# Late expert tiles processed in pairs: regrouped row loads, twelve weight slots, two tiles per PSUM bank, and per-pair semaphore counts

A Trainium2 kernel in raw Bass, reviewed for correctness before it was run.

## The reference

~~~python
import numpy as np
import jax
import jax.numpy as jnp
def _softmax(x, axis=-1):
    return jax.nn.softmax(x, axis=axis)
def _gelu(x):
    return jax.nn.gelu(x, approximate=True)
def _silu(x):
    return jax.nn.silu(x)
def _sigmoid(x):
    return jax.nn.sigmoid(x)
def _layernorm(x, axis=-1, eps=1e-05):
    m = jnp.mean(x, axis=axis, keepdims=True)
    v = jnp.var(x, axis=axis, keepdims=True)
    return (x - m) / jnp.sqrt(v + eps)
def _scatter_add(tgt, idx, src, axis=0):
    return tgt.at[idx].add(src)
def _segment_sum(src, seg, n):
    return jax.ops.segment_sum(src, seg, n)
kernel_name = 'mk_seq_postln_d1_jaxref_r8_bd0da1'
def setup_inputs(seed: int=0):
    np.random.seed(seed)
    _w = jnp.asarray
    def _L0_attn_setup():
        import jax, jax.numpy as jnp
        import numpy as np
        B, T, D, H = (4, 256, 128, 16)
        HD = D // H
        EPS = 1e-05
        NEG = 10000000000.0
        key = jax.random.key(seed)
        k1, k2, k3 = jax.random.split(key, 3)
        return {'target': jax.random.normal(k1, (B, T, D), dtype=jnp.float32), 'w_qkv': jax.random.normal(k2, (D, 3 * D), dtype=jnp.float32) * 0.02, 'w_proj': jax.random.normal(k3, (D, D), dtype=jnp.float32) * (0.02 / np.sqrt(24.0)), 'b_proj': jnp.zeros((D,), dtype=jnp.float32), 'ln_gamma': jnp.ones((D,), dtype=jnp.float32), 'ln_beta': jnp.zeros((D,), dtype=jnp.float32)}
    _L0_attn_in = _L0_attn_setup()
    def _L0_ffn_setup():
        import jax, jax.numpy as jnp
        import numpy as np
        B, S, D, E, F = (2, 128, 128, 14, 256)
        key = jax.random.key(seed)
        k0, k1, k2, k3 = jax.random.split(key, 4)
        h = jax.random.normal(k0, (B, S, D), jnp.float32)
        gate_w = jax.random.normal(k1, (E, D), jnp.float32) * 0.02
        w1 = jax.random.normal(k2, (E, D, F), jnp.float32) * (1.0 / np.sqrt(D).astype(np.float32))
        b1 = jnp.zeros((E, F), jnp.float32)
        w2 = jax.random.normal(k3, (E, F, D), jnp.float32) * (1.0 / np.sqrt(F).astype(np.float32))
        b2 = jnp.zeros((E, D), jnp.float32)
        return {'h': h, 'gate_w': gate_w, 'w1': w1, 'b1': b1, 'w2': w2, 'b2': b2}
    _L0_ffn_in = _L0_ffn_setup()
    _d = {'L0_attn_target': _L0_attn_in['target'], 'L0_attn_w_qkv': _L0_attn_in['w_qkv'], 'L0_attn_w_proj': _L0_attn_in['w_proj'], 'L0_attn_b_proj': _L0_attn_in['b_proj'], 'L0_attn_ln_gamma': _L0_attn_in['ln_gamma'], 'L0_attn_ln_beta': _L0_attn_in['ln_beta'], 'L0_ffn_gate_w': _L0_ffn_in['gate_w'], 'L0_ffn_w1': _L0_ffn_in['w1'], 'L0_ffn_b1': _L0_ffn_in['b1'], 'L0_ffn_w2': _L0_ffn_in['w2'], 'L0_ffn_b2': _L0_ffn_in['b2']}
    _x0 = _d['L0_attn_target']
    _d['L0_attn_target'] = jax.random.normal(jax.random.fold_in(jax.random.key(seed), 1), (16, 256, 128), dtype=_x0.dtype)
    del _x0
    return _d
def reference(L0_attn_target, L0_attn_w_qkv, L0_attn_w_proj, L0_attn_b_proj, L0_attn_ln_gamma, L0_attn_ln_beta, L0_ffn_gate_w, L0_ffn_w1, L0_ffn_b1, L0_ffn_w2, L0_ffn_b2):
    def _L0_attn_ref(target, w_qkv, w_proj, b_proj, ln_gamma, ln_beta):
        import jax, jax.numpy as jnp
        import numpy as np
        B, T, D, H = (4, 256, 128, 16)
        HD = D // H
        EPS = 1e-05
        NEG = 10000000000.0
        b, t, d = target.shape
        resid = target
        qkv = target @ w_qkv
        q, k, v = jnp.split(qkv, 3, axis=-1)
        q = q.reshape(b, t, H, HD).transpose(0, 2, 1, 3)
        k = k.reshape(b, t, H, HD).transpose(0, 2, 1, 3)
        v = v.reshape(b, t, H, HD).transpose(0, 2, 1, 3)
        scores = jnp.einsum('bhqd,bhkd->bhqk', q, k) * (1.0 / np.sqrt(HD))
        causal = (jnp.arange(t)[:, None] >= jnp.arange(t)[None, :]).astype(scores.dtype)
        scores = scores * causal - (1.0 - causal) * NEG
        attn = jax.nn.softmax(scores, axis=-1)
        out = jnp.einsum('bhqk,bhkd->bhqd', attn, v)
        out = out.transpose(0, 2, 1, 3).reshape(b, t, d)
        proj = out @ w_proj + b_proj
        x = proj + resid
        mu = jnp.mean(x, axis=-1, keepdims=True)
        var = jnp.var(x, axis=-1, keepdims=True)
        return (x - mu) * jax.lax.rsqrt(var + EPS) * ln_gamma + ln_beta
    def _L0_ffn_ref(h, gate_w, w1, b1, w2, b2):
        import jax, jax.numpy as jnp
        import numpy as np
        B, S, D, E, F = (2, 128, 128, 14, 256)
        Bb, Ss, Dd = h.shape
        x = h.reshape(Bb * Ss, Dd)
        logits = x @ gate_w.T
        probs = jax.nn.softmax(logits, axis=-1)
        top2_p, top2_i = jax.lax.top_k(probs, 2)
        w = top2_p / jnp.maximum(top2_p.sum(-1, keepdims=True), 1e-10)
        hh = jnp.einsum('nd,edf->nef', x, w1) + b1
        hh = jax.nn.gelu(hh, approximate=False)
        all_out = jnp.einsum('nef,efd->ned', hh, w2) + b2
        n = jnp.arange(x.shape[0])
        out0 = all_out[n, top2_i[:, 0]]
        out1 = all_out[n, top2_i[:, 1]]
        moe_out = w[:, 0:1] * out0 + w[:, 1:2] * out1
        result = jnp.clip(x + moe_out, -100.0, 100.0).reshape(Bb, Ss, Dd)
        return result
    x = L0_attn_target
    x = _layernorm(x + _L0_attn_ref(x, L0_attn_w_qkv, L0_attn_w_proj, L0_attn_b_proj, L0_attn_ln_gamma, L0_attn_ln_beta), axis=-1)
    x = _layernorm(x + _L0_ffn_ref(x, L0_ffn_gate_w, L0_ffn_w1, L0_ffn_b1, L0_ffn_w2, L0_ffn_b2), axis=-1)
    return x
_drawn_inputs = setup_inputs
def setup_inputs(seed=0):
    import zlib
    import numpy as np
    out = dict(_drawn_inputs(seed))
    spreads = {'L0_attn_b_proj': (0.0, 0.1),
     'L0_attn_ln_gamma': (1.0, 0.2),
     'L0_attn_ln_beta': (0.0, 0.1),
     'L0_ffn_b1': (0.0, 0.349),
     'L0_ffn_b2': (0.0, 0.1)}
    factors = {'L0_attn_w_qkv': 8.0, 'L0_attn_w_proj': 8.0}
    for name, (base, spread) in spreads.items():
        noise = np.random.default_rng([zlib.crc32(name.encode()), seed]).standard_normal(out[name].shape)
        drawn = base * np.exp(spread * noise) if base else spread * noise
        out[name] = jnp.asarray(drawn.astype(out[name].dtype))
    for name, factor in factors.items():
        out[name] = (out[name] * factor).astype(out[name].dtype)
    return out
~~~

## The kernel before

This version passed the check below.

Parts that the change does not touch are left out, as marked.

~~~python
from contextlib import ExitStack
import concourse.bass as bass
from concourse import mybir
F32 = mybir.dt.float32
BF16 = mybir.dt.bfloat16
U32 = mybir.dt.uint32
I32 = mybir.dt.int32
U8 = mybir.dt.uint8
ALU = mybir.AluOpType
ACT = mybir.ActivationFunctionType
X = mybir.AxisListType.X
P = 128
H = 16
EPS = 1e-5
NEG = -1e30
def after(eng, sem, count):
    if not isinstance(count, int) or count > 0:
        eng.wait_ge(sem, count)
def transformer_layer(nc, x, w_qkv, w_proj, b_proj, ln_gamma, ln_beta, gate_w, w1, b1, w2, b2, out):
    B, T, D = x.shape
    E, _, F = w1.shape
    HD = D // H
    SCALE = float(HD) ** -0.5
    TT = T // P
    NT = B * TT
    FC = F // P
    NP = H // 2
    TILE = P // 2
    SHIFT = 6
    R = 4
    assert D == P and T == 2 * P and H * HD == P
    N = B * T
    REGION = N + P
    ROW = D + 1
    XR = 6
    TILES = 2 * N // P + E - 1
    G1 = 11
    K1 = 30
    K2 = TILES - K1
    LISTED = -(-K2 // XR) * XR
    WORDS1, WORDS = K1 // XR, (K1 + LISTED) // XR
    assert K1 % XR == 0 and K1 <= LISTED <= P and (2 * G1 * T - E * (P - 1)) > (K1 - 1) * P
    GROUPS = (1, 1, 2, 2, 3, 3) + (4,) * 8 + (3,)
    assert sum(GROUPS) == K2
    PIECES = 8
    PIECE = P // PIECES
    assert E * PIECES <= P
    HR = 3
    YR = 10
    EXPERT_BITS = 4
    assert E <= 1 << EXPERT_BITS and EXPERT_BITS * XR <= 24
    assert 17 * (E - 1) < 1 << 8 and REGION // P == 33
    assert REGION % P == 0
    BLOCK_BYTES = P * ROW * 4
# ... lines 55 to 58 left out
    sorted_rows = nc.dram_tensor("sorted_rows", (E * REGION + P, ROW), F32, kind="Internal").ap()
    results = nc.dram_tensor("results", (2 * N, D), F32, kind="Internal").ap()
    x_tiles = x.rearrange("b (i p) d -> b p i d", p=P)
    out_chunks = out.rearrange("(c b) (i p) d -> c p (b i) d", b=2, p=P)
    with ExitStack() as ctx:
        def sb(name, shape, dt=F32):
            return ctx.enter_context(nc.sbuf_tensor(name, shape, dt))
        def ps(name, shape, dt=F32):
            return ctx.enter_context(nc.psum_tensor(name, shape, dt))
        def sem(name):
            return ctx.enter_context(nc.semaphore(name))
# ... lines 70 to 102 left out
        QUADS = H // 4
        VQ = 4 * 32 + 16
        V_SIZE = R * TT * QUADS * VQ
# ... lines 106 to 179 left out
        CH = 2 * TT
        STEPS = 5
        NCH = NT // CH
        diff = sb("diff", [P, NT])
        exp2 = sb("exp2", [P, NT])
        esum = sb("esum", [P, NT])
        wgt = sb("wgt", [P, NT, 2])
        tile_rows = sb("tile_rows", [P, XR + YR, ROW])
        rows = tile_rows[:, 0:XR]
        y_rows = tile_rows[:, XR:XR + YR]
        pad = flat[:, part_at:part_at + PIECE * ROW].rearrange("p (j d) -> p j d", d=ROW)
        assert part_at + PIECE * ROW <= 2 * NT * P + 512
        rows_t = sb("rows_t", [P, HR, P])
        assert XR % 2 == 0 and XR // 2 * SIZE <= (R - 1) * NP * T // 2
        expert_now = [half[:, :, :, :].rearrange("p r h q -> p (r h q)").bitcast(F32)[:, q * SIZE:q * SIZE + SIZE]
                      for half in (q_stack, k_stack) for q in range(XR // 2)]
        hT = sb("hT", [P, HR, FC, P])
        got = [stack[:, :, :, :].rearrange("p r h q -> p (r h q)").bitcast(F32)[:, 0:NT * D].rearrange(
            "p (i d) -> p i d", d=D) for stack in (q_stack, k_stack)]
        late = probs[:, :, :].rearrange("p n q -> p (n q)")
        late_rows = late[:, 0:K2 * ROW].rearrange("p (n c) -> p n c", c=ROW)
        def rows_of(s):
            return rows[:, s % XR] if s < K1 else late_rows[:, s - K1]
        OUT = 4
        clipped = late[:, 0:2 * CH * D].rearrange("p (c i d) -> p c i d", c=2, d=D)
        fin = late[:, 2 * CH * D:(2 + OUT) * CH * D].rearrange("p (c i d) -> p c i d", c=OUT, d=D)
# ... lines 206 to 214 left out
        S = [ps(f"S{i}", [P, 1024]) for i in range(2)]
        M_both = ps("M", [P, 1024])
        M = [M_both[:, 512 * i:512 * i + 512] for i in range(2)]
        maxima_of = (S[1], S[1], M_both, S[1], M_both, S[1])
        O = ps("O", [P, 512])
        G = ps("G", [P, 512])
# ... lines 221 to 224 left out
        def projected(t):
            return prepared(t)[1]
        top_i = M[0][:, T + TT * E:T + TT * E + TT * 8].bitcast(U32).rearrange("p (i k) -> p i k", i=TT)
        def turned(s):
            return S[1][:, 0:P] if s < K1 else (G, O)[s % 2][:, 0:P]
        def hidden_of(s, f):
            return S[0][:, s % 2 * 512 + f * P:s % 2 * 512 + f * P + P] if s < K1 else hidden[s % 2 * FC + f]
        def second(s):
            return (S[1][:, 512:512 + D], M[1][:, 0:D])[s % 2] if s < K1 else M[s % 2][:, 0:D]
        hidden = [S[i // FC][:, (i % FC) * 512:(i % FC) * 512 + P] for i in range(2 * FC)]
        wqk_in = sem("wqk_in")
        weights_in = sem("weights_in")
        experts_in = sem("experts_in")
        consts = sem("consts")
        masks = sem("masks")
        folded = sem("folded")
        ordered = sem("ordered")
        consts_v = sem("consts_v")
        warmed = sem("warmed")
# ... lines 244 to 348 left out
        FIRST = B + 3
# ... lines 350 to 355 left out
        AFTER = 6 + NP * (B + 5 - FIRST)
        def early_tile(step):
            def is_tile(n):
                return 0 <= n < K1
            def at(s):
                step(s, s % XR, s // XR, is_tile)
            return at
        def run(eng, body):
            for t in range(B + 6):
                body(t, t % R, t // R)
        def run_tiles(eng, body):
            def is_tile(n):
                return K1 <= n < TILES
            for s in range(K1, TILES + 5):
                body(s, s % XR, s // XR, is_tile)
        def x3(c, i):
            return x2_all[:, 2 * c + i // TT, (i % TT) * D:(i % TT) * D + D]
        def run_chunks(eng, *stages):
            def body(c, half):
                for lag, stage in stages:
                    if 0 <= c - lag < NCH:
                        stage(c - lag, (half - lag) % 2)
            for c in range(NCH + 4):
                body(c, c % 2)
        M_UNITS = [(1, 0, 2), (1, 2, 2), (0, 0, 4), (1, 4, 2), (1, 6, 2), (0, 4, 4)]
        NM = len(M_UNITS)
# ... lines 382 to 388 left out
        SELECTED = (3, 4, 5, 6)
        LAST_SELECTED = B - 3
# ... lines 391 to 400 left out
        def stack_count(t):
            return 16 * 14 * (t // R + 1)
        def wait_apart(eng, sem, count, *more):
            if not isinstance(count, int):
                count = eng.to_reg(count)
# ... lines 406 to 427 left out
        def _(sp):
# ... lines 429 to 504 left out
            for i in range(R):
                sp.wait_ge(scattered[i], 16 * 2 * TT * len(range(i, G1, R)))
            for s in range(K1):
                at = bytes_of(s)
                after(sp, rows_turned, s - XR + 1)
                after(sp, ids_copied, s - XR + 1)
                load_rows(s, at).then_inc(rows_in[s % XR], 16)
            sp.wait_ge(iotas, 6)
            sp.dma_start(sorted_rows[bass.ds(E * REGION, P)], pad[:, 0]).then_inc(padded, 16)
            sp.wait_ge(words_done, 4)
            for i in range(R):
                sp.wait_ge(scattered[i], 16 * 2 * TT * len(range(i, B, R)))
            sp.wait_ge(padded, 16)
            sp.wait_ge(pieces_sent, 16)
            sp.wait_ge(pv_done, 4 * B)
            for g, tiles_in in enumerate(GROUPS):
                if g >= XR:
                    sp.wait_ge(rows_turned, K1 + sum(GROUPS[:g - XR + 1]))
                for n in range(sum(GROUPS[:g]), sum(GROUPS[:g]) + tiles_in):
                    load_rows(K1 + n, bytes_of(K1 + n)).then_inc(rows_in[g % XR], 16)
            for q in range(YR):
                sp.wait_ge(sent[q], 16 * len(range(q, TILES, YR)))
            by_chunk = results.rearrange("(k p c i) d -> c k p i d", k=2, p=P, i=CH)
            for c in range(NCH):
                if c >= 2:
                    sp.wait_ge(got_in[c - 2], 32)
                if c == 0:
# ... lines 532 to 535 left out
                else:
                    for k in range(2):
                        sp.dma_start(got[k][:, bass.ts(c, CH)], by_chunk[c, k]).then_inc(got_in[c], 16)
            def store(c, half):
                if c < NCH - 1:
# ... lines 541 to 545 left out
            for i in range(OUT):
                sp.wait_ge(out_sent[i], 16 * len(range(i, NCH, OUT)))
        @block.gpsimd
        def _(pool):
            pool.memset(ident[:, :], 0.0).then_inc(consts, 1)
            pool.memset(minus_half[:, :], -0.5).then_inc(consts, 1)
            pool.wait_ge(consts, 2)
            pool.affine_select(out=ident[:, :], in_=ident[:, :], compare_op=ALU.not_equal, fill=1.0, base=0,
                               pattern=[[-1, P]], channel_multiplier=1).then_inc(consts, 1)
            pool.wait_ge(consts, 3)
            pool.tensor_copy(ident_bf[:, :], ident[:, :]).then_inc(consts, 1)
            pool.memset(zeroed(k_stack[:, 0]), 0).then_inc(keys_zeroed[0], 1)
            pool.memset(shift_ones[:, :], 1.0).then_inc(shift_consts, 1)
            pool.memset(zeros_bf[:, :], 0.0).then_inc(shift_consts, 1)
# ... lines 560 to 568 left out
            def zero_keys(some):
                for i in some:
                    pool.memset(zeroed(k_stack[:, i]), 0).then_inc(keys_zeroed[i], 1)
            def more_constants():
                pool.memset(v_heads[:, :, :, HD:32], 0.0).then_inc(consts_p, 1)
# ... lines 574 to 577 left out
                pool.iota(place[:, :, :, :].rearrange("p b i k -> p (b i) k"), pattern=[[1, NT], [N, 2]], base=0,
                          channel_multiplier=NT).then_inc(iotas, 1)
                pool.iota(tile_no_i[:, :], pattern=[[0, 1]], base=0, channel_multiplier=1).then_inc(iotas, 1)
                pool.wait_ge(iotas, 3)
                pool.affine_select(out=earlier[:, :], in_=earlier[:, :], compare_op=ALU.is_gt, fill=0.0, base=0,
                                   pattern=[[1, P]], channel_multiplier=-1).then_inc(iotas, 1)
            folded_masks()
            zero_keys([1])
            def send(s, q, turn, is_tile):
                if is_tile(s - 5):
                    slot = (s - 5) % YR
                    pool.wait_ge(y_biased, s - 4)
                    ids = y_rows[:, slot, D:ROW] if s - 5 < K1 else rows_of(s - 5)[:, D:ROW]
                    pool.indirect_dma_start(results, bass.IndirectOffsetOnAxis(ap=ids.bitcast(U32), axis=0),
                                            y_rows[:, slot, 0:D], None, bounds_check=2 * N - 1, oob_is_err=False).then_inc(sent[slot], 16)
            def body(t, r, lap):
                for u in range(NP):
                    if u == 4 and on(t - 5):
                        pool.wait_ge(stats2_done, 2 * TT * (t - 4))
                        pool.tensor_scalar(var_eps2[:, :], moments2[:, :, 1], EPS, None, ALU.add).then_inc(var2_done, 1)
                        pool.tensor_scalar(neg_mean2[:, :], moments2[:, :, 0], -1.0, None, ALU.mult).then_inc(var2_done, 1)
                        pool.wait_ge(var2_done, 2 * (t - 4))
                        pool.tensor_tensor(rstd2[:, :], var_eps2[:, :], minus_half[:, 0:TT], ALU.pow).then_inc(rstd2_done, 1)
                        pool.wait_ge(rstd2_done, t - 4)
                        pool.tensor_tensor(centre2[:, :], neg_mean2[:, :], rstd2[:, :], ALU.mult).then_inc(centred2, 1)
                    s, n = s_unit(t, u)
                    if on(s) and n in selected(s):
                        pool.wait_ge(exp_done, NP * s + n + 1)
                        for at in (0, T):
                            diag = probs[:, n, :].rearrange("p (a q) -> p a q", a=2)[:, :, at:at + P]
# ... lines 608 to 626 left out
                    for n in scatters(t, u) if on(t - 6) else ():
# ... lines 628 to 632 left out
                        pool.indirect_dma_start(sorted_rows, bass.IndirectOffsetOnAxis(
                            ap=row_no[:, q * 2 * TT + n:q * 2 * TT + n + 1], axis=0), x2[:, q, n % 2, n // 2], None).then_inc(scattered[q], 16)
                    if u == (0 if early(t) else 3) and on(t):
                        if t >= R:
# ... lines 637 to 650 left out
                    for s in first_steps(t, u):
                        early_tile(send)(s)
            run(pool, body)
            pool.wait_ge(pad_at_done, 1)
            pool.wait_ge(iotas, 6)
            pool.indirect_dma_start(sorted_rows, bass.IndirectOffsetOnAxis(ap=pad_at[0:E * PIECES, 0:1], axis=0),
                                    pad[0:E * PIECES].rearrange("p j d -> p (j d)"), None).then_inc(pieces_sent, 16)
            for s in range(AFTER, K1 + 5):
                early_tile(send)(s)
            run_tiles(pool, send)
            def add_up(c, half):
                residual = x2_all[:, bass.ts(c, 2), :].rearrange("p b (i d) -> p (b i) d", d=D)
                first = 0
                if c == 0:
                    pool.wait_ge(clipped_done, 1)
                    pool.tensor_tensor(residual[:, 0:TT], clipped[:, half, 0:TT], residual[:, 0:TT], ALU.add)
                    first = TT
                end = CH - 1 if c < NCH - 2 else TT
                if c == NCH - 1:
# ... lines 670 to 672 left out
            def invert(c, half):
# ... lines 674 to 679 left out
                pool.wait_ge(negated, c + 1)
                pool.tensor_tensor(minus_mean[:, half], neg_mean3[:, half], rstd3[:, half], ALU.mult).then_inc(minus_mean_done, 1)
            run_chunks(pool, (1, add_up), (2, invert))
        @block.scalar
        def _(act):
            act.wait_ge(consts, 4)
            act.activation(warm[:, :], minus_half[:, 0:1], ACT.Exp).then_inc(warmed, 1)
            def layers(s, q, turn, is_tile):
                if is_tile(s):
                    act.wait_ge(rows_turned, s + 1)
                    after(act, h_ready, FC * (s - HR + 1))
                    act.copy(rows_t[:, s % HR], turned(s)).then_inc(rows_copied, 1)
                if is_tile(s - 2):
                    after(act, layer2_done, s - 2 - HR + 1)
                    for f in range(FC):
                        act.wait_ge(h_ready, FC * (s - 2) + (f + 1 if s - 2 >= K1 else FC))
                        act.activation(hT[:, (s - 2) % HR, f], hidden_of(s - 2, f), ACT.Gelu,
                                       bias=expert_now[(s - 2) % XR][:, AT_B1 + f:AT_B1 + f + 1]).then_inc(gelu_done, 1)
            def body(t, r, lap):
                for u in range(NP):
                    s, n = s_unit(t, u)
                    if on(s):
                        act.wait_ge(s_ready, NP * s + n + 1)
                        after(act, pv_done, 4 * s - 4 + n // 2 + 1)
                        act.activation(probs[:, n].rearrange("p (a q) -> p a q", a=2),
                                       S[0][:, :].rearrange("p (a q) -> p a q", a=2)[:, :, 0:T + P], ACT.Exp,
                                       scale=SCALE).then_inc(exp_done, 1)
                    if u == 1 and on(t) and t > 2:
                        act.wait_ge(xT_ready, t + 1)
                        act.copy(xT[:, r], G[:, 0:T]).then_inc(xT_copied, 1)
                    if u == (0 if early(t) else 2) and on(t):
                        act.wait_ge(qk_ready, t + 1)
                        if t >= R:
                            act.wait_ge(stacked[r], stack_count(t - R))
                        act.copy(part_h[:, r], projected(t).rearrange("p (w q) -> p w q", w=2)).then_inc(h_split, 1)
                    if u == 0 and on(t) and early(t):
                        act.wait_ge(keys_zeroed[t], 1)
                        act.wait_ge(h_split, t + 1)
                        act.dma_start(k_stack[0:P:HD, r], part_h[:, r, 1]).then_inc(stacked[r], 16)
                    if u == (0 if early(t) else 3) and on(t):
                        act.wait_ge(rest_left, t + 1)
                        act.copy(part_m[:, r], rest[:, :, :]).then_inc(m_split, 1)
                    if u == 0 and on(t) and early(t):
                        for n in (2, 4)[t == 0:]:
                            act.dma_start(k_stack[n:P:HD, r], part_h[:, r, 1]).then_inc(stacked[r], 16)
                        act.wait_ge(m_split, t + 1)
                        for n in (1, 5):
                            act.dma_start(k_stack[n:P:HD, r], part_m[:, r, 1]).then_inc(stacked[r], 16)
                        act.wait_ge(l_split, t + 1)
                        act.dma_start(k_stack[3:P:HD, r], part_l[:, r, 1]).then_inc(stacked[r], 16)
                    if u == 3 and on(t - 4):
                        act.wait_ge(pv_done, 4 * (t - 3))
# ... lines 732 to 747 left out
                    if u == 6 and on(t - 4):
                        act.wait_ge(on_turned, t - 3)
                        act.copy(heads_n_t[:, :], G[:, 0:T]).then_inc(on_copied, 1)
                    if u == 7 and on(t - 2):
                        act.wait_ge(shift_turned, t - 1)
# ... lines 753 to 755 left out
                        if t == 2:
                            act.wait_ge(shift_copied, 1)
                            act.dma_start(q_stack[SHIFT:P:TILE, 0], shift_t[0:H * TT, 0]).then_inc(shifted, 16)
                    if u == 7 and on(t - 5):
                        act.wait_ge(x2_done, t - 4)
                        act.copy(x2[:, (r - 5) % R, 1, :, 0:D], x2[:, (r - 5) % R, 0, :, 0:D]).then_inc(x2_twice, 1)
                    if u == 7 and on(t - 2):
                        act.wait_ge(shift_left, t - 1)
                        act.mul(shift_t[H * TT:2 * H * TT, (r - 2) % R], M[1][H * TT:2 * H * TT, 0:P], -1.0).then_inc(shift_copied, 1)
                    if u == 7 and on(t - 5):
                        act.copy(x2_all[:, t - 5].rearrange("p (i d) -> p i d", i=TT), x2[:, (r - 5) % R, 0, :, 0:D]).then_inc(x2_kept, 1)
                    if u == 7 and on(t - 3):
                        act.wait_ge(pv_done, 4 * (t - 3) + 2)
                        after(act, o_turned, 2 * (t - 3))
                        act.copy(heads_t[:, 0], O[:, 0:T]).then_inc(o_copied, 1)
                    if t == FIRST and u == 1:
                        act.activation(warm[:, :], minus_half[:, 0:1], ACT.Gelu).then_inc(warmed, 1)
                    for s in first_steps(t, u):
                        early_tile(layers)(s)
            run(act, body)
            for s in range(AFTER, K1 + 5):
                early_tile(layers)(s)
            act.wait_ge(wt, 1)
            act.activation(exp2[:, :], diff[:, :], ACT.Exp).then_inc(exp2_done, 1)
            act.activation(warm[:, :], minus_half[:, 0:1], ACT.Gelu).then_inc(warmed, 1)
            run_tiles(act, layers)
            def finish(c, half):
                if c == NCH - 1:
                    return
                if c < NCH - 2:
                    act.wait_ge(minus_mean_done, c + 1)
                else:
                    act.wait_ge(moe_rstd, NCH - 2 + STEPS)
                after(act, out_sent[c % OUT], 16 * (c // OUT))
                for i in range(CH):
# ... lines 791 to 793 left out
            def negate(c, half):
# ... lines 795 to 800 left out
                act.mul(neg_mean3[:, half], moments3[:, half, :, 0], -1.0).then_inc(negated, 1)
            act.activation(warm[:, :], ident[:, 0:1], ACT.Sqrt).then_inc(warmed, 1)
            run_chunks(act, (2, negate), (3, finish))
        @block.vector
        def _(dve):
            dve.memset(zeroed(q_stack[:, 0]), 0).then_inc(queries_zeroed[0], 1)
            dve.memset(ones_bf[:, :], 1.0).then_inc(numbered, 1)
            dve.memset(ones_e[:, :], 1.0).then_inc(numbered, 1)
# ... lines 809 to 850 left out
            def keep_values(t, r):
                dve.wait_ge(v_ready, t + 1)
                dve.tensor_copy(values_of(r), O[:, 0:T].rearrange("p (n j d) -> p n j d", j=4, d=HD)).then_inc(v_copied, 1)
            def place_pieces():
# ... lines 855 to 858 left out
                dve.wait_ge(pieces_placed, 1)
                dve.tensor_scalar(piece_skip[:, :], piece_no[:, :], float(REGION - P), None, ALU.mult).then_inc(pieces_placed, 1)
                dve.wait_ge(pieces_placed, 2)
                dve.wait_ge(numbered, 3 + E + 2 + XR)
                dve.scalar_tensor_tensor(out=piece_first[:, :], in0=tile_no[:, :], scalar=float(PIECE), in1=piece_skip[:, :],
                                         op0=ALU.mult, op1=ALU.add).then_inc(pieces_placed, 1)
            word = [0]
            def layers(s, q, turn, is_tile):
                if is_tile(s):
                    if q == 0:
                        word[0] = experts_of(dve, turn)
                    e = expert(word[0], q)
                    after(dve, y_biased, s - XR + 1)
                    dve.tensor_copy(expert_now[q], experts[:, bass.ds(e * SIZE, SIZE)]).then_inc(expert_ready, 1)
                if is_tile(s - 1) and s - 1 < K1:
                    after(dve, sent[(s - 1) % YR], 16 * ((s - 1) // YR))
                    dve.wait_ge(rows_turned, s)
                    dve.tensor_copy(y_rows[:, (s - 1) % YR, D:ROW].bitcast(U32),
                                    rows[:, (s - 1) % XR, D:ROW].bitcast(U32)).then_inc(ids_copied, 1)
                if is_tile(s - 5):
                    if s - 5 >= K1:
                        dve.wait_ge(sent[(s - 5) % YR], 16 * ((s - 5) // YR))
                    dve.wait_ge(layer2_done, s - 4)
                    dve.tensor_tensor(y_rows[:, (s - 5) % YR, 0:D], second(s - 5), expert_now[(s - 5) % XR][:, AT_B2:AT_W2],
                                      ALU.add).then_inc(y_biased, 1)
                n = s - (K1 + 8)
                if n == -1:
                    weigh()
                if n == 0:
                    dve.wait_ge(wt, 4)
                    dve.wait_ge(pv_done, 4 * B)
                    dve.wait_ge(v_ready, B)
                    dve.wait_ge(padded, 16)
                    dve.wait_ge(pieces_sent, 16)
                for i in range(2 * n, 2 * n + 2) if 0 <= n < NT else ():
                    dve.tensor_scalar(diag[:, i], ident[:, :], wgt[:, i // 2, i % 2:i % 2 + 1], None, ALU.mult).then_inc(diag_done, 1)
            def weigh():
                dve.wait_ge(exp2_done, 1)
                dve.tensor_scalar(esum[:, :], exp2[:, :], 1.0, None, ALU.add).then_inc(wt, 1)
                dve.wait_ge(wt, 2)
                dve.reciprocal(wgt[:, :, 0], esum[:, :]).then_inc(wt, 1)
                dve.wait_ge(wt, 3)
                dve.tensor_tensor(wgt[:, :, 1], wgt[:, :, 0], exp2[:, :], ALU.mult).then_inc(wt, 1)
            def clear_pad():
                for i in range(R):
                    dve.wait_ge(stacked[i], stack_count(B - R + i))
                dve.memset(pad[:, :, :], 0.0).then_inc(iotas, 1)
                dve.wait_ge(iotas, 5)
                dve.memset(pad[:, :, D:ROW].bitcast(U32), 2 * N).then_inc(iotas, 1)
            def first_counts():
                dve.tensor_scalar(full_i[:, :], O[:, 2 * TT * E:2 * TT * E + E], 0.0, None, ALU.add).then_inc(first_table, 1)
            def first_list():
# ... lines 911 to 916 left out
                dve.wait_ge(first_table, 5)
                dve.tensor_tensor_scan(full_end[:, :], ones_e[:, :], full_tiles[:, :], 0.0, ALU.mult, ALU.add).then_inc(first_table, 1)
                dve.tensor_scalar(full_skip[:, :], full_tiles[:, :], -1.0, float(REGION // P), ALU.mult, ALU.add).then_inc(first_table, 1)
                dve.wait_ge(numbered, 3 + E + 2 + XR)
                dve.wait_ge(first_table, 7)
                dve.tensor_scalar(full_ended[:, :], full_end[:, :], tile_no[:, 0:1], None, ALU.is_le).then_inc(first_table, 1)
                dve.tensor_scalar(done_end[:, 1:E + 1], full_end[:, :], float(K1), None, ALU.min).then_inc(first_table, 1)
                dve.wait_ge(first_table, 8)
                dve.tensor_tensor(full_skipped[:, :], full_ended[:, :], full_skip[:, :], ALU.mult).then_inc(first_table, 1)
                dve.tensor_reduce(n_ended[:, :], full_ended[:, :], X, ALU.add).then_inc(first_table, 1)
                dve.wait_ge(first_table, 11)
# ... lines 928 to 1114 left out
            dve.wait_ge(table, 4)
            dve.tensor_tensor_scan(tiles_end[:, :], ones_e[:, :], left[:, :], 0.0, ALU.mult, ALU.add).then_inc(table, 1)
            dve.tensor_tensor(skip[:, :], done_skip[:, :], left[:, :], ALU.subtract).then_inc(table, 1)
            dve.wait_ge(top_done, TT * B)
# ... lines 1119 to 1121 left out
            dve.tensor_tensor(pad_at[0:E * PIECES], O[0:E * PIECES, 0:1], piece_first[0:E * PIECES], ALU.add).then_inc(pad_at_done, 1)
            dve.tensor_tensor(diff[:, :], tv[:, :, 1], tv[:, :, 0], ALU.subtract).then_inc(wt, 1)
            dve.wait_ge(table, 6)
            dve.wait_ge(numbered, 3 + E + 2 + XR)
            dve.tensor_scalar(ended[:, :], tiles_end[:, :], tile_no[:, 0:1], None, ALU.is_le).then_inc(table, 1)
            dve.wait_ge(table, 7)
            dve.tensor_tensor(skipped[:, :], ended[:, :], skip[:, :], ALU.mult).then_inc(table, 1)
            dve.tensor_reduce(n_ended[:, :], ended[:, :], X, ALU.add).then_inc(table, 1)
            dve.wait_ge(table, 9)
            dve.tensor_reduce(n_skipped[:, :], skipped[:, :], X, ALU.add).then_inc(table, 1)
            dve.tensor_scalar(tile_f[:, 0:1], n_ended[:, :], float(E - 1), None, ALU.min).then_inc(tile_f_done, 1)
            dve.wait_ge(table, 10)
            dve.tensor_tensor(tile_f[:, 1:2], tile_at[:, :], n_skipped[:, :], ALU.add).then_inc(tile_f_done, 1)
            early_tile(layers)(AFTER)
            pack(G, K1, K2, WORDS1, 2)
            for s in range(AFTER + 1, K1 + 5):
                early_tile(layers)(s)
            dve.wait_ge(words_done, 4)
            run_tiles(dve, layers)
            def clip(c, half):
                after(dve, x3_done, c - 1)
                if c == 0:
                    for i in range(2):
                        dve.wait_ge(acc_done, i + 1)
                        dve.tensor_scalar(clipped[:, half, TT * i:TT * i + TT], first_acc[i].rearrange("p (i d) -> p i d", d=D), 100.0, -100.0,
                                          ALU.min, ALU.max).then_inc(clipped_done, 1)
                else:
                    dve.wait_ge(acc_done, c + 2)
                    dve.tensor_scalar(clipped[:, half], acc[c][:, :].rearrange("p (i d) -> p i d", d=D), 100.0, -100.0,
                                      ALU.min, ALU.max).then_inc(clipped_done, 1)
                wait_apart(dve, clipped_done, c + 2)
                if c < NCH - 2:
# ... lines 1154 to 1209 left out
        def _(pe):
# ... lines 1211 to 1261 left out
            def values(t, r, s, k):
# ... lines 1263 to 1271 left out
                for half, of, nq in ((0, 0, T), (1, T, P)):
                    for j in range(4):
                        h = 4 * k + j
                        at = ((b * TT + half) * QUADS + k) * VQ + 32 * j - 16 * (k % 2)
                        last = pe.matmul(O[32 * j:32 * j + 32, T - nq:T], v_flat[:, at:at + 32],
                                         probs[:, h // 2, (h % 2) * (T + P) + of:(h % 2) * (T + P) + of + nq],
                                         start=(half == 0 and k % 2 == 0), stop=(half == 1 and k % 2 == 1), skip_group_check=True)
                last.then_inc(pv_done, 1)
            def turn_heads(t, i):
                for k in range(2):
# ... lines 1282 to 1292 left out
            def project(t, r):
                pe.wait_ge(xT_copied, t + 1)
                if t == 0:
                    pe.wait_ge(consts_v, 1)
                for w in range(2):
                    last = pe.matmul(projected(t)[:, w * T:w * T + T], wqk[:, w], xT[:, r], start=True, stop=True)
                last.then_inc(qk_ready, 1)
            def layers(s, q, turn, is_tile):
                if is_tile(s):
                    if s < K1:
                        pe.wait_ge(rows_in[q], 16 * (turn + 1))
                    else:
                        g, _ = group_of(s - K1)
                        pe.wait_ge(rows_in[g % XR], group_count(g))
                    after(pe, rows_copied, s if s < K1 else s - 1)
                    pe.transpose(turned(s), rows_of(s)[:, 0:D], ident[:, :]).then_inc(rows_turned, 1)
                if is_tile(s - 2):
                    pe.wait_ge(rows_copied, s - 1)
                    pe.wait_ge(expert_ready, s - 1)
                    after(pe, gelu_done, FC * (s - 3))
                    if s - 2 == K1:
                        pe.wait_ge(gelu_done, FC * K1)
                        pe.wait_ge(y_biased, K1)
                    for f in range(FC):
                        pe.matmul(hidden_of(s - 2, f), expert_now[(s - 2) % XR][:, f * P:f * P + P], rows_t[:, (s - 2) % HR],
                                  start=True, stop=True).then_inc(h_ready, 1)
                if is_tile(s - 4):
                    pe.wait_ge(gelu_done, FC * (s - 3))
                    after(pe, y_biased, s - 5)
                    for f in range(FC):
                        last = pe.matmul(second(s - 4), hT[:, (s - 4) % HR, f],
                                         expert_now[(s - 4) % XR][:, AT_W2 + f * D:AT_W2 + f * D + D],
                                         start=(f == 0), stop=(f == FC - 1))
                    last.then_inc(layer2_done, 1)
            def turn_list(to, lists):
                pe.wait_ge(tile_f_done, 2 * lists)
                for w in range(2):
                    last = pe.transpose(to[0:1, w * P:w * P + P], tile_f[:, w:w + 1], ident[:, :])
                last.then_inc(tile_turned, 1)
            def body(t, r, lap):
                for u in range(NP):
                    m, i = m_unit(t, u)
# ... lines 1335 to 1440 left out
                    if t == FIRST and u == 2:
                        pe.wait_ge(words_done, 2)
                        pe.wait_ge(exp_done, NP * B)
                    for s in first_steps(t, u):
                        early_tile(layers)(s)
            run(pe, body)
            pe.wait_ge(seen_done, B + 1)
            pe.wait_ge(y_ready, B)
            pe.matmul(G[:, 0:E], ones_bf[:, :], seen[B % 2], start=True, stop=True).then_inc(counts_ready, 1)
            pe.wait_ge(seen_widened, 1)
            pe.matmul(O[0:E * PIECES, 0:1], seen_wide[:, :, :].rearrange("p e j -> p (e j)"), ones_bf[:, 0:1], start=True, stop=True).then_inc(counts_ready, 1)
            early_tile(layers)(AFTER)
            turn_list(G, 2)
            for s in range(AFTER + 1, K1 + 5):
                early_tile(layers)(s)
            pe.wait_ge(words_done, 4)
            pe.wait_ge(o_copied, 2 * B)
            pe.wait_ge(pad_at_done, 1)
            pe.wait_ge(chosen_done, B)
            run_tiles(pe, layers)
            pe.wait_ge(x2_kept, B)
            def residual(to, b, nb):
                pe.matmul(to, ident[:, :], x2_all[:, b:b + nb, :].rearrange("p b n -> p (b n)"), start=True, stop=False,
                          skip_group_check=True)
            pe.wait_ge(rows_copied, TILES)
            residual(first_acc[0], 0, 1)
            residual(acc[1][:, :], 2, 2)
            pe.wait_ge(gelu_done, FC * TILES)
            for c in range(2, NCH - 2):
                residual(acc[c][:, :], 2 * c, 2)
            pe.wait_ge(y_biased, TILES)
            residual(first_acc[1], 1, 1)
            residual(acc[NCH - 2][:, :], 2 * (NCH - 2), 2)
            pe.wait_ge(diag_done, 2 * NT)
            for c in range(NCH):
                if c == 2:
                    pe.wait_ge(clipped_done, 1)
                    residual(acc[NCH - 1][:, :], 2 * (NCH - 1), 2)
                for i in range(CH):
                    if i == 0 or (c == 0 and i == TT):
# ... lines 1481 to 1487 left out
_INS = ['L0_attn_target', 'L0_attn_w_qkv', 'L0_attn_w_proj', 'L0_attn_b_proj', 'L0_attn_ln_gamma', 'L0_attn_ln_beta',
        'L0_ffn_gate_w', 'L0_ffn_w1', 'L0_ffn_b1', 'L0_ffn_w2', 'L0_ffn_b2']
_OUTS = [((16, 256, 128), 'float32')]
def kernel(**inputs):
# ... lines 1492 to 1497 left out
    for name in _INS:
        a = _np.ascontiguousarray(inputs[name])
        arrays[f"in_{name}_dram"] = a
        args.append(nc.dram_tensor(f"in_{name}_dram", a.shape, _mybir.dt.from_np(a.dtype), kind="ExternalInput").ap())
    for i, (shape, dtype) in enumerate(_OUTS):
        dt = _mybir.dt.from_np(_np.dtype(dtype))
        args.append(nc.dram_tensor(f"out_{i}_dram", shape, dt, kind="ExternalOutput").ap())
# ... lines 1505 to 1509 left out
~~~

## The change

The 47 expert tiles that run after the attention phase now move through the engines two at a time, so one semaphore step, one row copy and one set of waits serves 256 rows. Each pair gets one bank for its transposes, one for its hidden activations and one for its second-layer output, while `rows_t` and `hT` double to hold three pairs. Expert weights rotate through twelve slots in the finished query and key stacks, so the vector engine can fetch well ahead. Row-load groups become even in size, so that a pair never straddles two groups.

~~~diff
--- before.py
+++ after.py
@@ -39,9 +39,9 @@
     K2 = TILES - K1
     LISTED = -(-K2 // XR) * XR
     WORDS1, WORDS = K1 // XR, (K1 + LISTED) // XR
     assert K1 % XR == 0 and K1 <= LISTED <= P and (2 * G1 * T - E * (P - 1)) > (K1 - 1) * P
-    GROUPS = (1, 1, 2, 2, 3, 3) + (4,) * 8 + (3,)
+    GROUPS = (2, 2) + (4,) * 10 + (3,)
     assert sum(GROUPS) == K2
     PIECES = 8
     PIECE = P // PIECES
     assert E * PIECES <= P
@@ -188,13 +188,17 @@
         rows = tile_rows[:, 0:XR]
         y_rows = tile_rows[:, XR:XR + YR]
         pad = flat[:, part_at:part_at + PIECE * ROW].rearrange("p (j d) -> p j d", d=ROW)
         assert part_at + PIECE * ROW <= 2 * NT * P + 512
-        rows_t = sb("rows_t", [P, HR, P])
+        rows_t = sb("rows_t", [P, 2 * HR, P])
         assert XR % 2 == 0 and XR // 2 * SIZE <= (R - 1) * NP * T // 2
         expert_now = [half[:, :, :, :].rearrange("p r h q -> p (r h q)").bitcast(F32)[:, q * SIZE:q * SIZE + SIZE]
                       for half in (q_stack, k_stack) for q in range(XR // 2)]
-        hT = sb("hT", [P, HR, FC, P])
+        hT = sb("hT", [P, 2 * HR, FC, P])
+        IN_STACK = 6
+        assert IN_STACK * SIZE <= R * NP * T // 2
+        weights_slots = [half[:, :, :, :].rearrange("p r h q -> p (r h q)").bitcast(F32)[:, q * SIZE:q * SIZE + SIZE]
+                         for lot in (range(IN_STACK // 2, IN_STACK), range(IN_STACK // 2)) for half in (q_stack, k_stack) for q in lot]
         got = [stack[:, :, :, :].rearrange("p r h q -> p (r h q)").bitcast(F32)[:, 0:NT * D].rearrange(
             "p (i d) -> p i d", d=D) for stack in (q_stack, k_stack)]
         late = probs[:, :, :].rearrange("p n q -> p (n q)")
         late_rows = late[:, 0:K2 * ROW].rearrange("p (n c) -> p n c", c=ROW)
@@ -230,8 +234,22 @@
         def hidden_of(s, f):
             return S[0][:, s % 2 * 512 + f * P:s % 2 * 512 + f * P + P] if s < K1 else hidden[s % 2 * FC + f]
         def second(s):
             return (S[1][:, 512:512 + D], M[1][:, 0:D])[s % 2] if s < K1 else M[s % 2][:, 0:D]
+        PAIRS = (K2 + 1) // 2
+        def of_pair(j):
+            return range(K1 + 2 * j, min(K1 + 2 * j + 2, TILES))
+        def turned_pair(j, n):
+            return (G, O)[j % 2][:, 0:n * P]
+        def hidden_pair(j, i, f):
+            bank = S[j % 4 // 2][:, j % 2 * 512:j % 2 * 512 + 512]
+            return bank[:, (i * FC + f) * P:(i * FC + f + 1) * P]
+        def second_pair(j, i):
+            return M[j % 2][:, i * D:i * D + D]
+        def slot_of(j, i):
+            return 2 * (j % HR) + i
+        def weights_of(j, i):
+            return weights_slots[(2 * j + i) % len(weights_slots)]
         hidden = [S[i // FC][:, (i % FC) * 512:(i % FC) * 512 + P] for i in range(2 * FC)]
         wqk_in = sem("wqk_in")
         weights_in = sem("weights_in")
         experts_in = sem("experts_in")
@@ -362,13 +380,13 @@
             return at
         def run(eng, body):
             for t in range(B + 6):
                 body(t, t % R, t // R)
-        def run_tiles(eng, body):
-            def is_tile(n):
-                return K1 <= n < TILES
-            for s in range(K1, TILES + 5):
-                body(s, s % XR, s // XR, is_tile)
+        def run_pairs(eng, *stages):
+            for u in range(PAIRS + 5):
+                for lag, stage in stages:
+                    if 0 <= u - lag < PAIRS:
+                        stage(u - lag)
         def x3(c, i):
             return x2_all[:, 2 * c + i // TT, (i % TT) * D:(i % TT) * D + D]
         def run_chunks(eng, *stages):
             def body(c, half):
@@ -518,9 +536,9 @@
             sp.wait_ge(pieces_sent, 16)
             sp.wait_ge(pv_done, 4 * B)
             for g, tiles_in in enumerate(GROUPS):
                 if g >= XR:
-                    sp.wait_ge(rows_turned, K1 + sum(GROUPS[:g - XR + 1]))
+                    sp.wait_ge(rows_turned, K1 + sum(GROUPS[:g - XR + 1]) // 2)
                 for n in range(sum(GROUPS[:g]), sum(GROUPS[:g]) + tiles_in):
                     load_rows(K1 + n, bytes_of(K1 + n)).then_inc(rows_in[g % XR], 16)
             for q in range(YR):
                 sp.wait_ge(sent[q], 16 * len(range(q, TILES, YR)))
@@ -586,10 +604,9 @@
             def send(s, q, turn, is_tile):
                 if is_tile(s - 5):
                     slot = (s - 5) % YR
                     pool.wait_ge(y_biased, s - 4)
-                    ids = y_rows[:, slot, D:ROW] if s - 5 < K1 else rows_of(s - 5)[:, D:ROW]
-                    pool.indirect_dma_start(results, bass.IndirectOffsetOnAxis(ap=ids.bitcast(U32), axis=0),
+                    pool.indirect_dma_start(results, bass.IndirectOffsetOnAxis(ap=y_rows[:, slot, D:ROW].bitcast(U32), axis=0),
                                             y_rows[:, slot, 0:D], None, bounds_check=2 * N - 1, oob_is_err=False).then_inc(sent[slot], 16)
             def body(t, r, lap):
                 for u in range(NP):
                     if u == 4 and on(t - 5):
@@ -656,9 +673,14 @@
             pool.indirect_dma_start(sorted_rows, bass.IndirectOffsetOnAxis(ap=pad_at[0:E * PIECES, 0:1], axis=0),
                                     pad[0:E * PIECES].rearrange("p j d -> p (j d)"), None).then_inc(pieces_sent, 16)
             for s in range(AFTER, K1 + 5):
                 early_tile(send)(s)
-            run_tiles(pool, send)
+            def send_pair(j):
+                pool.wait_ge(y_biased, K1 + j + 1)
+                for s in of_pair(j):
+                    pool.indirect_dma_start(results, bass.IndirectOffsetOnAxis(ap=rows_of(s)[:, D:ROW].bitcast(U32), axis=0),
+                                            y_rows[:, s % YR, 0:D], None, bounds_check=2 * N - 1, oob_is_err=False).then_inc(sent[s % YR], 16)
+            run_pairs(pool, (0, send_pair))
             def add_up(c, half):
                 residual = x2_all[:, bass.ts(c, 2), :].rearrange("p b (i d) -> p (b i) d", d=D)
                 first = 0
                 if c == 0:
@@ -691,9 +713,9 @@
                     act.copy(rows_t[:, s % HR], turned(s)).then_inc(rows_copied, 1)
                 if is_tile(s - 2):
                     after(act, layer2_done, s - 2 - HR + 1)
                     for f in range(FC):
-                        act.wait_ge(h_ready, FC * (s - 2) + (f + 1 if s - 2 >= K1 else FC))
+                        act.wait_ge(h_ready, FC * (s - 1))
                         act.activation(hT[:, (s - 2) % HR, f], hidden_of(s - 2, f), ACT.Gelu,
                                        bias=expert_now[(s - 2) % XR][:, AT_B1 + f:AT_B1 + f + 1]).then_inc(gelu_done, 1)
             def body(t, r, lap):
                 for u in range(NP):
@@ -777,9 +799,22 @@
                 early_tile(layers)(s)
             act.wait_ge(wt, 1)
             act.activation(exp2[:, :], diff[:, :], ACT.Exp).then_inc(exp2_done, 1)
             act.activation(warm[:, :], minus_half[:, 0:1], ACT.Gelu).then_inc(warmed, 1)
-            run_tiles(act, layers)
+            def copy_pair(j):
+                act.wait_ge(rows_turned, K1 + j + 1)
+                act.wait_ge(h_ready, FC * K1 + max(0, j - HR + 1))
+                n = len(of_pair(j))
+                act.copy(rows_t[:, slot_of(j, 0):slot_of(j, 0) + n].rearrange("p i q -> p (i q)"), turned_pair(j, n)).then_inc(rows_copied, 1)
+            def gelu_pair(j):
+                act.wait_ge(h_ready, FC * K1 + j + 1)
+                act.wait_ge(layer2_done, K1 + max(0, j - HR + 1))
+                for i in range(len(of_pair(j))):
+                    for f in range(FC):
+                        last = act.activation(hT[:, slot_of(j, i), f], hidden_pair(j, i, f), ACT.Gelu,
+                                              bias=weights_of(j, i)[:, AT_B1 + f:AT_B1 + f + 1])
+                last.then_inc(gelu_done, 1)
+            run_pairs(act, (0, copy_pair), (2, gelu_pair))
             def finish(c, half):
                 if c == NCH - 1:
                     return
                 if c < NCH - 2:
@@ -869,30 +904,17 @@
                         word[0] = experts_of(dve, turn)
                     e = expert(word[0], q)
                     after(dve, y_biased, s - XR + 1)
                     dve.tensor_copy(expert_now[q], experts[:, bass.ds(e * SIZE, SIZE)]).then_inc(expert_ready, 1)
-                if is_tile(s - 1) and s - 1 < K1:
+                if is_tile(s - 1):
                     after(dve, sent[(s - 1) % YR], 16 * ((s - 1) // YR))
                     dve.wait_ge(rows_turned, s)
                     dve.tensor_copy(y_rows[:, (s - 1) % YR, D:ROW].bitcast(U32),
                                     rows[:, (s - 1) % XR, D:ROW].bitcast(U32)).then_inc(ids_copied, 1)
                 if is_tile(s - 5):
-                    if s - 5 >= K1:
-                        dve.wait_ge(sent[(s - 5) % YR], 16 * ((s - 5) // YR))
                     dve.wait_ge(layer2_done, s - 4)
                     dve.tensor_tensor(y_rows[:, (s - 5) % YR, 0:D], second(s - 5), expert_now[(s - 5) % XR][:, AT_B2:AT_W2],
                                       ALU.add).then_inc(y_biased, 1)
-                n = s - (K1 + 8)
-                if n == -1:
-                    weigh()
-                if n == 0:
-                    dve.wait_ge(wt, 4)
-                    dve.wait_ge(pv_done, 4 * B)
-                    dve.wait_ge(v_ready, B)
-                    dve.wait_ge(padded, 16)
-                    dve.wait_ge(pieces_sent, 16)
-                for i in range(2 * n, 2 * n + 2) if 0 <= n < NT else ():
-                    dve.tensor_scalar(diag[:, i], ident[:, :], wgt[:, i // 2, i % 2:i % 2 + 1], None, ALU.mult).then_inc(diag_done, 1)
             def weigh():
                 dve.wait_ge(exp2_done, 1)
                 dve.tensor_scalar(esum[:, :], exp2[:, :], 1.0, None, ALU.add).then_inc(wt, 1)
                 dve.wait_ge(wt, 2)
@@ -1136,9 +1158,34 @@
             pack(G, K1, K2, WORDS1, 2)
             for s in range(AFTER + 1, K1 + 5):
                 early_tile(layers)(s)
             dve.wait_ge(words_done, 4)
-            run_tiles(dve, layers)
+            dve.wait_ge(s_ready, NP * B)
+            def fetch_pair(j):
+                for i, s in enumerate(of_pair(j)):
+                    if s % XR == 0:
+                        word[0] = experts_of(dve, s // XR)
+                    e = expert(word[0], s % XR)
+                    last = dve.tensor_copy(weights_of(j, i), experts[:, bass.ds(e * SIZE, SIZE)])
+                last.then_inc(expert_ready, 1)
+            def bias_pair(j):
+                for i, s in enumerate(of_pair(j)):
+                    dve.wait_ge(sent[s % YR], 16 * (s // YR))
+                    if i == 0:
+                        dve.wait_ge(layer2_done, K1 + j + 1)
+                    last = dve.tensor_tensor(y_rows[:, s % YR, 0:D], second_pair(j, i), weights_of(j, i)[:, AT_B2:AT_W2], ALU.add)
+                last.then_inc(y_biased, 1)
+            def diagonals(j):
+                if j == 0:
+                    weigh()
+                    dve.wait_ge(wt, 4)
+                    dve.wait_ge(pv_done, 4 * B)
+                    dve.wait_ge(v_ready, B)
+                    dve.wait_ge(padded, 16)
+                    dve.wait_ge(pieces_sent, 16)
+                for i in range(4 * j, min(4 * j + 4, 2 * NT)):
+                    dve.tensor_scalar(diag[:, i], ident[:, :], wgt[:, i // 2, i % 2:i % 2 + 1], None, ALU.mult).then_inc(diag_done, 1)
+            run_pairs(dve, (0, fetch_pair), (5, bias_pair), (4, diagonals))
             def clip(c, half):
                 after(dve, x3_done, c - 1)
                 if c == 0:
                     for i in range(2):
@@ -1298,22 +1345,15 @@
                     last = pe.matmul(projected(t)[:, w * T:w * T + T], wqk[:, w], xT[:, r], start=True, stop=True)
                 last.then_inc(qk_ready, 1)
             def layers(s, q, turn, is_tile):
                 if is_tile(s):
-                    if s < K1:
-                        pe.wait_ge(rows_in[q], 16 * (turn + 1))
-                    else:
-                        g, _ = group_of(s - K1)
-                        pe.wait_ge(rows_in[g % XR], group_count(g))
-                    after(pe, rows_copied, s if s < K1 else s - 1)
+                    pe.wait_ge(rows_in[q], 16 * (turn + 1))
+                    after(pe, rows_copied, s)
                     pe.transpose(turned(s), rows_of(s)[:, 0:D], ident[:, :]).then_inc(rows_turned, 1)
                 if is_tile(s - 2):
                     pe.wait_ge(rows_copied, s - 1)
                     pe.wait_ge(expert_ready, s - 1)
                     after(pe, gelu_done, FC * (s - 3))
-                    if s - 2 == K1:
-                        pe.wait_ge(gelu_done, FC * K1)
-                        pe.wait_ge(y_biased, K1)
                     for f in range(FC):
                         pe.matmul(hidden_of(s - 2, f), expert_now[(s - 2) % XR][:, f * P:f * P + P], rows_t[:, (s - 2) % HR],
                                   start=True, stop=True).then_inc(h_ready, 1)
                 if is_tile(s - 4):
@@ -1456,20 +1496,47 @@
             pe.wait_ge(words_done, 4)
             pe.wait_ge(o_copied, 2 * B)
             pe.wait_ge(pad_at_done, 1)
             pe.wait_ge(chosen_done, B)
-            run_tiles(pe, layers)
+            def turn_pair(j):
+                for i, s in enumerate(of_pair(j)):
+                    g, _ = group_of(s - K1)
+                    if i == 0:
+                        pe.wait_ge(rows_in[g % XR], group_count(g))
+                        pe.wait_ge(rows_copied, K1 + max(0, j - 1))
+                    last = pe.transpose(turned_pair(j, 2)[:, i * P:i * P + P], rows_of(s)[:, 0:D], ident[:, :])
+                last.then_inc(rows_turned, 1)
+            def hidden_of_pair(j):
+                pe.wait_ge(rows_copied, K1 + j + 1)
+                pe.wait_ge(expert_ready, K1 + j + 1)
+                if j == 0:
+                    pe.wait_ge(gelu_done, FC * K1)
+                    pe.wait_ge(y_biased, K1)
+                for i in range(len(of_pair(j))):
+                    for f in range(FC):
+                        last = pe.matmul(hidden_pair(j, i, f), weights_of(j, i)[:, f * P:f * P + P], rows_t[:, slot_of(j, i)],
+                                         start=True, stop=True)
+                last.then_inc(h_ready, 1)
+            def second_of_pair(j):
+                pe.wait_ge(gelu_done, FC * K1 + j + 1)
+                pe.wait_ge(y_biased, K1 + max(0, j - 1))
+                for i in range(len(of_pair(j))):
+                    for f in range(FC):
+                        last = pe.matmul(second_pair(j, i), hT[:, slot_of(j, i), f],
+                                         weights_of(j, i)[:, AT_W2 + f * D:AT_W2 + f * D + D], start=(f == 0), stop=(f == FC - 1))
+                last.then_inc(layer2_done, 1)
+            run_pairs(pe, (0, turn_pair), (2, hidden_of_pair), (4, second_of_pair))
             pe.wait_ge(x2_kept, B)
             def residual(to, b, nb):
                 pe.matmul(to, ident[:, :], x2_all[:, b:b + nb, :].rearrange("p b n -> p (b n)"), start=True, stop=False,
                           skip_group_check=True)
-            pe.wait_ge(rows_copied, TILES)
+            pe.wait_ge(rows_copied, K1 + PAIRS)
             residual(first_acc[0], 0, 1)
             residual(acc[1][:, :], 2, 2)
-            pe.wait_ge(gelu_done, FC * TILES)
+            pe.wait_ge(gelu_done, FC * K1 + PAIRS)
             for c in range(2, NCH - 2):
                 residual(acc[c][:, :], 2 * c, 2)
-            pe.wait_ge(y_biased, TILES)
+            pe.wait_ge(y_biased, K1 + PAIRS)
             residual(first_acc[1], 1, 1)
             residual(acc[NCH - 2][:, :], 2 * (NCH - 2), 2)
             pe.wait_ge(diag_done, 2 * NT)
             for c in range(NCH):
~~~

## The check

The check is the build for the chip, then a run in the instruction-level simulator with its race detector on. The run must end, and the outputs must be finite and agree with the reference within bounds. The ways it can end:

A. it passes
B. a data race: two accesses to the same memory (SBUF, PSUM or DRAM) that nothing orders, a PSUM bank conflict among them
C. a semaphore race: a wait that different increments can meet, or an increment or clear that is not ordered with a wait and can change what the wait sees
D. deadlock or hang: instructions wait on each other for ever, whether the build finds the cycle, the simulator stops, or the run times out
E. NaN or inf turns up in an output or on the way
F. wrong values: finite, but they differ from the reference by more than the check allows
G. a read of memory that was never written or still holds another tile's data, or an access out of bounds
H. the build refuses the kernel: no space, an operand or instruction that the hardware rules do not allow, or a check of the builder such as low-precision accumulation
I. the chip stops the program with an error

## The review, before the run

Constants: TILES = 77, K1 = 30, K2 = 47, PAIRS = 24, and the last pair holds one tile. GROUPS sums to 4 + 40 + 3 = 47. All groups but the last are even, so each pair lies in one group, and the single `rows_in` wait at `i == 0` covers both tiles.

**Semaphore totals.** After the early tiles, `rows_turned`, `rows_copied`, `expert_ready`, `layer2_done` and `y_biased` stand at K1; `h_ready` and `gelu_done` stand at FC*K1 = 60. Each then rises by one per pair. The visible late waits use these bases, and the final PE waits became `K1 + PAIRS` and `FC * K1 + PAIRS`. SP's reuse wait halves an even prefix sum: g = 6 waits K1+1, g = 12 waits K1+12.

**PSUM.**
- G/O: `turn_pair(j)` waits `rows_copied` K1+j-1, so pair j-2 is copied. Earlier users are covered by `words_done`, `o_copied`, `pad_at_done` and `chosen_done`.
- S: hidden banks rotate over four. Before `hidden_of_pair(j)`, PE has run `second_of_pair(j-3)`, which waited for gelu of pair j-3, so bank j-4 is free. The early users are closed by `gelu_done` FC*K1 and `y_biased` K1 at j = 0.
- M: `second_of_pair(j)` waits `y_biased` K1+j-1, so pair j-2 is read.
- Groups sharing a bank run one after another and close before the next start. Clearing written-bits leaves finished data intact. The widest use is 512 columns.

**SBUF rings.**
- `rows_t`: `copy_pair(j)` waits for hidden of j-3.
- `hT`: `gelu_pair(j)` waits for layer two of j-3. For j < 3 both wait for all early tiles.
- `y_rows`: ten slots are five pairs, and the `sent` wait of 16*(s//YR) counts every earlier send of that slot.
- Late rows have one place per tile, so the send can still read its ids there.

**Weight slots.** SIZE is 256+2+128+256 = 642, and 6*642 = 3852 <= 4096. The first six indices are slots 3..5 of both stacks, disjoint from early `expert_now`. They reach into stack 3, and `dve.wait_ge(s_ready, NP * B)` is present. Indices 6..11 reuse the early slots from pair 3, after DVE has waited for all early `layer2_done`.

**Least trusted place.** `fetch_pair(j)` overwrites the slot of pair j-6 with no wait of its own; the per-tile code had `after(dve, y_biased, s - XR + 1)`. PE and ACT readers are closed because `bias_pair(j-6)`, at trip j-1, waited `layer2_done` K1+j-5, which follows gelu. What remains is DVE's read of b2 in that bias, ordered against the new copy only by program order on one engine. It is read-then-overwrite, not a read of fresh data. The strict FIFO read order makes it safe unless the detector demands a semaphore even there. Pairs 21 to 23 have no diagonals in between.

**Multi-instruction increments.** Gelu, fetch and bias signal only on the last instruction. This relies on in-order completion, as unchanged PE code does.

**Deadlock walk.** PE trip u needs copy u-2, fetch u-2, gelu u-4 and bias u-6. ACT trip u needs turn u, hidden u-2 and second u-5. DVE bias at trip u needs second u-5 and sends of u-10. Each of these dependencies is issued earlier or in the same trip ahead of its consumer. `diagonals(0)` waits only for `exp2` and earlier work, and 16 pairs produce all 64 diagonals.

**Reuse afterwards.** `got` overwrites the weight stacks only after every `sent`, which follows all bias, layer-two and gelu reads.

**Space.** `rows_t` and `hT` add 4608 bytes per partition. The visible big tensors come to roughly 170 KB of about 208 KiB. The omitted ones are unknown, but a refusal looks unlikely.

**Indices and numerics.** `s % XR == 0` falls only on the first tile of a pair; words 5..12 are used of 13. The arithmetic per tile is unchanged.

Chances: A 76, B 10, C 3, D 3, E 1, F 2, G 1, H 4, I 0.
Forecast: A.

## The result

The version failed with a data race.

~~~text
RaceCondition: Single-core race (core 0)
WRITE(q_stack) without proper synchronization with prior op READ(q_stack) which is DVE instruction #728, but this WRITE is only synchronized with DVE instructions through #721.
Prior Instruction I-5383 : DVE TensorTensor wait:S[layer2_done]>=31 out=[dt.float32@tile_rows_set+774:[[2064, 128], [1, 128]]] in=[dt.float32@M_set:[[1024, 128], [1, 128]], dt.float32@q_stack_set+2184:[[4096, 128], [1, 128]]] op=AluOpType.add 
Current Instruction I-5399 : DVE TensorCopy out=[dt.float32@q_stack_set+1926:[[4096, 128], [1, 642]]] in=[dt.float32@experts_set:R[DVE_tmp_5406][[8988, 128], [1, 642]]] 
~~~

## The repair

A later version passed the same check. Against the failing version:

~~~diff
--- before.py
+++ after.py
@@ -1155,18 +1155,19 @@
             dve.wait_ge(table, 10)
             dve.tensor_tensor(tile_f[:, 1:2], tile_at[:, :], n_skipped[:, :], ALU.add).then_inc(tile_f_done, 1)
             early_tile(layers)(AFTER)
             pack(G, K1, K2, WORDS1, 2)
             for s in range(AFTER + 1, K1 + 5):
                 early_tile(layers)(s)
             dve.wait_ge(words_done, 4)
             dve.wait_ge(s_ready, NP * B)
             def fetch_pair(j):
+                dve.wait_ge(y_biased, K1 + max(0, j - 5))
                 for i, s in enumerate(of_pair(j)):
                     if s % XR == 0:
                         word[0] = experts_of(dve, s // XR)
                     e = expert(word[0], s % XR)
                     last = dve.tensor_copy(weights_of(j, i), experts[:, bass.ds(e * SIZE, SIZE)])
                 last.then_inc(expert_ready, 1)
             def bias_pair(j):
                 for i, s in enumerate(of_pair(j)):
                     dve.wait_ge(sent[s % YR], 16 * (s // YR))
~~~

## Why

The race is between two DVE instructions that nothing but program order keeps apart.

**Placing the prior read.** It waits `layer2_done>=31`. In `bias_pair` that wait is `dve.wait_ge(layer2_done, K1 + j + 1)`. With K1 = 30 it is the first tile of `bias_pair(0)`, s = 30. The early tiles never wait above 30. Its output at 774 = 6*129 is `y_rows` slot 0. Its input at 2184 = 3*642 + 258 is the b2 part of slot 3 in `q_stack`, which is `weights_slots[0]`.

**Placing the write.** It covers 642 elements from 1926 = 3*642, so it refills the same slot. Slots repeat after twelve tiles, by `weights_slots[(2 * j + i) % len(weights_slots)]`. The first refill after pair 0 is the first copy of `fetch_pair(6)`.

**Why nothing orders them.** DVE runs `run_pairs(dve, (0, fetch_pair), (5, bias_pair), (4, diagonals))`. `bias_pair(0)` is in trip 5 and `fetch_pair(6)` opens trip 6. Between them come the second bias of pair 0 and the four products of `diagonals(1)`, and no semaphore wait that covers the bias. `fetch_pair` itself holds no wait.

**Where 721 comes from.** In trip 4, `diagonals(0)` waits `dve.wait_ge(wt, 4)`, which proves the last product of `weigh()` done. Counting engine instructions from there gives four `diag` products, two copies of `fetch_pair(5)`, then the first bias of pair 0. That bias is the seventh, and 721 + 7 = 728. The `layer2_done` wait adds nothing newer. PE reaches `second_of_pair(0)` after `hidden_of_pair(2)`, so it vouches only for DVE's copies through pair 2, and for the early biases.

**What the change removed.** The old per-tile path waited `after(dve, y_biased, s - XR + 1)` before each late weight copy. That wait covered exactly this reuse. The early path still has it; the pair path did not carry it over.

PE and ACT reads of the slot are ordered. `bias_pair(0)` waits for layer two of pair 0, which follows that pair's Gelu.

**The repair.** The one added line is `dve.wait_ge(y_biased, K1 + max(0, j - 5))`. At j = 6 it waits for 31, a value reached only when the last bias of pair 0 completes. The passing run shows that this increment, carried by the second bias, also covers the first. Every later fetch waits for the pair six before it in the same way. By the code, pairs 6 to 23 all had this gap, though the report stops at the first. The line adds a real order between read and overwrite, so it does more than silence the check. It adds no deadlock, because `bias_pair(j - 6)` stands one trip earlier in DVE's own order.

For j up to 5 the line waits for 30. The failing run passed those fetches without a report, so the message does not call for that part. By the code, older waits covered the early slots:
- the last early `layer2_done` wait vouches for biases through tile 27, enough for pairs 3 and 4;
- the `wt` wait vouches for tiles 28 and 29, enough for pair 5.

The regrouped loads, PSUM pair banks, halved `rows_turned` count and `s_ready` wait are unchanged by the repair and have no part in the fault.

The runs do not settle whether wrong weights could ever be read. The failing run stopped on ordering, not on values.

## On a chip

No harm on a chip is shown: the Trainium skill's page "PSUM — Partial Sum Buffer" calls VectorE's queue strict FIFO, and by the code at least one other DVE instruction lies between each b2 read and the copy that overwrites it, so a wrong value looks unlikely. The skill's page "VectorE: DVE Perf Modes" warns that the pipeline drain does not make a same-engine read-after-write safe, and it measures nothing for a read followed by an overwrite in a later instruction. That this instance would be harmless is therefore an inference, not run.

## The review in hindsight

The review found the right place and chose another letter. Under "Least trusted place" it said that `fetch_pair(j)` overwrites the slot of pair j-6 "with no wait of its own". It quoted the wait that was removed and narrowed the hazard to DVE's own read of b2.

The step that went wrong is: "The strict FIFO read order makes it safe unless the detector demands a semaphore even there." It left the detector's rule open, and the forecast then took it that the race detector accepts issue order on one engine as an order between a read and a later overwrite. The check has that detector on, so its rule decides the letter.

The code gave a strong hint. The early path waits on `y_biased` before refilling a slot, and only DVE raises that semaphore. PE and ACT could have been covered by `layer2_done` alone, so that wait also orders DVE's own read. DVE waits on its own `wt` counts in `weigh()` as well. Having found the place where such a wait was dropped, the review gave B 10 in 100.

Its slot arithmetic, its closing of the PE and ACT readers and its remark that pairs 21 to 23 have no diagonals in between are right.

## What to carry to other kernels

When a loop is regrouped or its ring lengthened, list every wait that guarded the reuse of a slot and find its counterpart in the new code, including waits of an engine on its own semaphore. This race detector reported a DVE read followed by a DVE overwrite although both sit in one in-order stream, so program order alone did not pass the check here. For each overwrite, ask which semaphore value proves the last read complete, on the same engine too.
